# A change to a kernel

A Trainium2 kernel in raw Bass. Each change is traced through the code before it is run; then its result is given, and at the end why.

## The inputs

From the reference program:

~~~python
kernel_name = 'mk_seq_preln_d1_jaxref_r4_4c0f5b'
~~~

The reference program's inputs, by name, type and shape:

~~~text
L0_attn_x: float32 [2, 4096, 256]
L0_attn_Wq: float32 [256, 256]
L0_attn_Wk: float32 [256, 256]
L0_attn_Wv: float32 [256, 256]
L0_attn_Wo: float32 [256, 256]
L0_attn_Wf1: float32 [256, 16]
L0_attn_Wf2: float32 [16, 256]
L0_attn_Wg1: float32 [256, 16]
L0_attn_Wg2: float32 [16, 256]
L0_attn_norm_weight: float32 [256]
L0_ffn_w_q: float32 [256, 2048]
L0_ffn_bn_gamma: float32 [2048]
L0_ffn_bn_beta: float32 [2048]
L0_ffn_keys: float32 [8, 64, 2, 128]
L0_ffn_down_embed: float32 [4096, 256]
L0_ffn_up_embed: float32 [4096, 256]
~~~

## The kernel

This version passes the check below. Parts that the changes do not touch are left out, as marked.

~~~python
import concourse.bass as bass
from concourse import mybir
from contextlib import ExitStack
BATCH, SEQ, E = 2, 4096, 256
HEADS, D = 16, 16
P = 128
TOKENS = BATCH * SEQ
EG = E // P
TILE = 512
SUB = TILE // P
STEPS = SEQ // TILE
LN_EPS = 1e-5
FH, KD, TOPK, KEYS = 8, 128, 8, 64
QG = 2 * FH
QC = QG * KD
SIMS = QG * KEYS
EHI, ELO = 128, 32
CAND = 20
XSCALE = 1024.0
PSCALE = 16384.0
GSCALE = 2.0 ** -24
SMALLEST = 2.0 ** -100
SUBTILES = TOKENS // P
f32 = mybir.dt.float32
f16 = mybir.dt.float16
bf16 = mybir.dt.bfloat16
u32 = mybir.dt.uint32
ALU = mybir.AluOpType
ACT = mybir.ActivationFunctionType
AX = mybir.AxisListType
PP_STEPS = 13
QUAD = 32
UNITS = EG * D
NS = 8
NPROD = 4
LAG = 3
def inner(ap, n):
    if len(ap.shape) == 2:
        return ap.rearrange("p (a o) -> p a o", o=1).broadcast_to([ap.shape[0], ap.shape[1], n])
    return ap.rearrange("p a (b o) -> p a b o", o=1).broadcast_to([*ap.shape, n])
def attention(nc, x, wq, wk, wv, wo, wf1, wf2, wg1, wg2, norm_w, c_ident, c_sel, c_red, c_bm, x1_dram, x2t_dram, cacc):
    x_v = x.rearrange("b (ts p) e -> b p ts e", p=P)
    x1_v = x1_dram.rearrange("(b ts p) e -> b p ts e", b=BATCH, p=P)
    x2t_v = x2t_dram.rearrange("m p k t -> p m k t")
    with ExitStack() as ctx:
        def sb(name, shape, dt=f32):
            return ctx.enter_context(nc.sbuf_tensor(name, shape, dt))
        def ps(name, shape):
            return ctx.enter_context(nc.psum_tensor(name, shape, f32))
        def sem(name):
            return ctx.enter_context(nc.semaphore(name))
        ident = sb("ident", [P, P])
        sel_f = sb("sel_f", [3 * QUAD, 4 * P])
# ... lines 54 to 135 left out
        CARRIES = UNITS // 4
        STACKED = 12 * 16
        def none_before(n):
            return isinstance(n, int) and n == 0
        WLOADS = 13
        def passes(eng, body):
            body(0, True, False)
            with eng.Fori(1, STEPS - 1) as it:
                body(it, False, False)
            body(STEPS - 1, False, True)
        block = ctx.enter_context(nc.Block())
        @block.sync
        def _(sp):
            for dst, src in ((ident[:], c_ident), (sel_f[:], c_sel), (red[:].rearrange("p a b -> p (a b)"), c_red),
                             (bm[:], c_bm)):
                sp.dma_start(dst, src).then_inc(s_wload, 16)
            for dst, src in ((w_q, wq), (w_k, wk), (w_v, wv), (w_o, wo)):
                sp.dma_start(dst[:], src.rearrange("(c p) n -> p c n", p=P)).then_inc(s_wload, 16)
            sp.dma_start(nw[:], norm_w.rearrange("(c p) -> p c", p=P), allow_slow_non_contiguous=True).then_inc(s_wload, 16)
            sp.wait_ge(s_const, 1)
            sp.dma_start(w_low[:, :, 0:16], wf1.rearrange("(c p) n -> p c n", p=P)).then_inc(s_wload, 16)
            sp.dma_start(w_low[:, :, 32:48], wg1.rearrange("(c p) n -> p c n", p=P)).then_inc(s_wload, 16)
            sp.dma_start(w_up[0:16, :], wf2).then_inc(s_wload, 16)
            sp.dma_start(w_up[32:48, :], wg2).then_inc(s_wload, 16)
            def load_in(n, it, b):
                if not none_before(n):
                    sp.wait_ge(s_xn, n)
                sp.dma_start(x_in[:], x_v[b, :, bass.ds(it * SUB, SUB), :]).then_inc(s_xin, 16)
            def load_res(n, it, b):
                if not none_before(n):
                    sp.wait_ge(s_x1, n)
                sp.dma_start(x_res[:], x_v[b, :, bass.ds(it * SUB, SUB), :]).then_inc(s_xres, 16)
            def store(n, it, b):
                sp.wait_ge(s_x2t, n + 1)
                sp.dma_start(x2t_v[:, bass.ds(it * SUB + b * (SEQ // P), SUB), :, :], x2t[:]).then_inc(s_x2st, 16)
                sp.dma_start(x1_v[b, :, bass.ts(it, SUB), :], x1[:]).then_inc(s_x1st, 16)
            def stack(n, b):
                if not (isinstance(n, int) and n < 2):
                    sp.wait_ge(s_vb, (n - 1) * UNITS)
                sp.wait_ge(s_vsplit, n + 1)
                for q in range(4):
                    for part in range(3):
                        sp.dma_start(v_s[b][part * QUAD:(part + 1) * QUAD, q], v_p[q * QUAD:(q + 1) * QUAD, part]).then_inc(s_vs, 16)
            load_in(0, 0, 0)
            load_in(1, 0, 1)
            stack(0, 0)
            def body(it, first, last):
                n = it * 2
                if not last:
                    load_in(n + 2, it + 1, 0)
                load_res(n, it, 0)
                stack(n + 1, 1)
                if not first:
                    store(n - 1, it - 1, 1)
                if not last:
                    load_in(n + 3, it + 1, 1)
                load_res(n + 1, it, 1)
                if not last:
                    stack(n + 2, 0)
                store(n, it, 0)
            passes(sp, body)
            store(2 * STEPS - 1, STEPS - 1, 1)
            sp.wait_ge(s_x1st, 32 * STEPS)
            sp.wait_ge(s_x2st, 32 * STEPS)
        @block.gpsimd
        def _(pool):
            nc.gpsimd.memset(w_low[:], 0.0).then_inc(s_const, 1)
            nc.gpsimd.memset(mhalf[:], -0.5)
            nc.gpsimd.memset(eps[:], LN_EPS)
            for b in range(BATCH):
                nc.gpsimd.memset(carry[b][:], 0.0)
            nc.gpsimd.memset(cacc[:], 0.0)
            nc.gpsimd.memset(x2[:, :, E:E + 1], 1.0)
            pool.drain().then_inc(s_const, 1)
            def head_rstd(n):
                pool.wait_ge(s_var, n + 1)
                nc.gpsimd.tensor_tensor(rstd[:], veps[:], mhalf[:], ALU.pow).then_inc(s_rstd, 1)
            def tail_rstd(n):
                pool.wait_ge(s_var2, n + 1)
                nc.gpsimd.tensor_tensor(rstd2[:], veps2[:], mhalf[:], ALU.pow).then_inc(s_rstd2, 1)
            def heavy(n, b, tail, head):
                for u in range(UNITS):
                    pool.wait_ge(s_scan, n * UNITS + u + 1)
                    if u >= NPROD or not none_before(n):
                        pool.wait_ge(s_red, n * UNITS + u - NPROD + 1)
                    nc.gpsimd.tensor_tensor(prod[:, u % NPROD, :], state[:, u % NS, :], q_s[b][:, u // D, :],
                                            ALU.mult).then_inc(s_prod, 1)
                    if head and u == 1:
                        head_rstd(n + 1)
                    if tail and u == 14:
                        tail_rstd(n - 1)
            head_rstd(0)
            def body(it, first, last):
                heavy(it * 2, 0, not first, True)
                heavy(it * 2 + 1, 1, True, not last)
            passes(pool, body)
            tail_rstd(2 * STEPS - 1)
        @block.scalar
        def _(act):
            def evac(n, b, step, out, func):
                act.wait_ge(s_ppfull, n * PP_STEPS + step + 1)
                nc.scalar.activation(out, pp[(b * PP_STEPS + step) % 2][0:out.shape[0], :], func).then_inc(s_ppfree, 1)
            def turned(n, b):
                for c in range(EG):
                    evac(n, b, c, xt[:, c, :], ACT.Copy)
            def values(n, b):
                if not none_before(n):
                    act.wait_ge(s_vsplit, n)
                for g in range(EG):
                    evac(n, b, 2 + g, v_f[:, g, :], ACT.Copy)
                evac(n, b, 4, low[:], ACT.Copy)
            def query(n, b, g):
                evac(n, b, 5 + g, q_s[b][:, g, :], ACT.Silu)
# ... lines 249 to 255 left out
            def tail_sq(n, g):
                act.wait_ge(s_og, n * EG + g + 1)
                ts = slice(g * TILE, (g + 1) * TILE)
                nc.scalar.activation(sq[:, ts], og[:, ts], ACT.Square).then_inc(s_sq, 1)
            def tail_rms(n):
                act.wait_ge(s_ms, n + 1)
                nc.scalar.activation(sq[:], pm[:].rearrange("p c t -> p (c t)"), ACT.Ln, bias=eps[:, 0:1]).then_inc(s_lns, 1)
                act.wait_ge(s_lns, n + 1)
                nc.scalar.activation(sq[:], sq[:], ACT.Exp, scale=-0.5).then_inc(s_rms, 1)
# ... lines 265 to 294 left out
            def body(it, first, last):
                n = it * 2
                during(n, 0, not first, True)
                during(n + 1, 1, True, not last)
# ... lines 299 to 303 left out
        def _(dve):
# ... lines 305 to 310 left out
            def head_stats(n):
# ... lines 312 to 317 left out
                dve.drain()
                nc.vector.tensor_scalar(veps[:], mv[:, :, 1], LN_EPS, None, ALU.add).then_inc(s_var, 1)
            def head_norm(n):
                dve.wait_ge(s_rstd, n + 1)
# ... lines 322 to 334 left out
            def head_split_rest(n):
                dve.drain()
                nc.vector.tensor_copy(v_p[:, 1], v_r[:])
                dve.drain()
                nc.vector.tensor_tensor(v_p[:, 2], v_r[:], v_p[:, 1], ALU.subtract).then_inc(s_vsplit, 1)
            def tail_gate(n, b, g):
                dve.wait_ge(s_red, n * UNITS + (g + 1) * D)
                dve.wait_ge(s_ppfree, n * PP_STEPS + PP_STEPS)
                nc.vector.tensor_tensor(og[:, g * TILE:(g + 1) * TILE], o_ps[:, g, :], g_s[b][:, g, :], ALU.mult).then_inc(s_og, 1)
            def tail_ogn(n):
                dve.wait_ge(s_rms, n + 1)
                nc.vector.tensor_tensor(og[:], og[:], sq[:], ALU.mult).then_inc(s_ogn, 1)
            def tail_x1(n):
# ... lines 348 to 351 left out
                nc.vector.tensor_tensor(x1[:].rearrange("p s e -> p (s e)"), pm[:].rearrange("p c t -> p (c t)"),
                                        x_res[:].rearrange("p s e -> p (s e)"), ALU.add).then_inc(s_x1, 1)
            def tail_stats(n):
                dve.drain()
# ... lines 356 to 360 left out
                dve.drain()
                nc.vector.tensor_scalar(veps2[:], mv2[:, :, 1], LN_EPS, None, ALU.add).then_inc(s_var2, 1)
            def tail_norm(n):
                dve.wait_ge(s_rstd2, n + 1)
                for s in range(SUB):
                    i = nc.vector.tensor_scalar(x2[:, s, 0:E], x1[:, s, :], mv2[:, s, 0:1], rstd2[:, s:s + 1],
                                                ALU.subtract, ALU.mult)
                i.then_inc(s_x2, 1)
            def tail_low(n):
                dve.wait_ge(s_x2h, n + 1)
                for c in range(EG):
                    i = nc.vector.scalar_tensor_tensor(x2t[:, :, EG + c, :], pm[:, c, :].rearrange("p (s t) -> p s t", t=P), XSCALE,
                                                       x2t[:, :, c, :], ALU.mult, ALU.subtract)
                i.then_inc(s_x2t, 1)
            def tail_cacc(n):
                dve.wait_ge(s_cov, n + 1)
                nc.vector.tensor_tensor(cacc[:], pm[:, :, 0:E + 1], cacc[:], ALU.add).then_inc(s_cacc, 1)
            def kv_mult(n, b, u):
                dve.wait_ge(s_vb, n * UNITS + u + 1)
                if u >= 2 or not none_before(n):
                    dve.wait_ge(s_scan, n * UNITS + u - 1)
                nc.vector.tensor_tensor(kv[:, u % 2, :], vb[u % 2][:], k_s[b][:, u // D, :], ALU.mult).then_inc(s_kv, 1)
            def scan(n, b, u):
# ... lines 384 to 387 left out
                nc.vector.tensor_tensor_scan(state[:, u % NS, :], f_s[b][:, u // D, :], kv[:, u % 2, :],
                                             carry[b][:, u:u + 1], ALU.mult, ALU.add).then_inc(s_scan, 1)
            def save_carry(n, b, j):
                dve.wait_ge(s_scan, n * UNITS + 4 * j + 4)
                u = 4 * j
                nc.vector.tensor_copy(carry[b][:, u:u + 4], state[:, u % NS:u % NS + 4, TILE - 1]).then_inc(s_carry, 1)
# ... lines 394 to 431 left out
            def body(it, first, last):
                heavy(it * 2, 0, not first, True)
                heavy(it * 2 + 1, 1, True, not last)
# ... lines 435 to 447 left out
            def pp_bank(n, b, step):
                if step >= 2 or not none_before(n):
                    pe.wait_ge(s_ppfree, n * PP_STEPS + step - 1)
                return pp[(b * PP_STEPS + step) % 2]
# ... lines 452 to 504 left out
            def spread(n, b, u):
                if u >= 2 or not none_before(n):
                    pe.wait_ge(s_kv, n * UNITS + u - 1)
                nc.tensor.matmul(vb[u % 2][:], sel[:, u % 4, :], v_s[b][:, u % D // 4, u // D, :], start=True,
                                 stop=True).then_inc(s_vb, 1)
# ... lines 510 to 544 left out
            def body(it, first, last):
                heavy(it * 2, 0, not first, True)
                heavy(it * 2 + 1, 1, True, not last)
# ... lines 548 to 557 left out
def fold(nc, fw_q, gamma, beta, keys, down, up, c_ident, c_iota, c_iotac, cacc, res):
    m_w, m_c, ones3, ident, down_t, up_s, iota, iotac, scl = res
    with ExitStack() as ctx:
        def sb(name, shape, dt=f32):
            return ctx.enter_context(nc.sbuf_tensor(name, shape, dt))
        def ps(name, shape):
            return ctx.enter_context(nc.psum_tensor(name, shape, f32))
        def sem(name):
            return ctx.enter_context(nc.semaphore(name))
# ... lines 567 to 577 left out
        cc = sb("cc", [P, EG, E])
# ... lines 579 to 620 left out
        LOADS = 6
        NKEYT = QG // 8
        NWT = QG // 2
        NDT = EG * ELO // 4
        @block.sync
        def _(sp):
            sp.dma_start(stage[:], down.rearrange("(p l) c -> p l c", l=ELO)).then_inc(s_dn, 16)
            sp.dma_start(ident[:], c_ident).then_inc(s_id, 16)
            sp.dma_start(fq[:], fw_q.rearrange("(c p) n -> p c n", p=P)).then_inc(s_ld, 16)
            sp.dma_start(kn[:], keys.rearrange("h k p d -> k h p d")).then_inc(s_ld, 16)
            sp.dma_start(gam[:], gamma.rearrange("(g p) -> p g", p=P), allow_slow_non_contiguous=True).then_inc(s_ld, 16)
            sp.dma_start(bet[:], beta.rearrange("(g p) -> p g", p=P), allow_slow_non_contiguous=True).then_inc(s_ld, 16)
            sp.dma_start(io_f[:], c_iota).then_inc(s_ld, 16)
            sp.dma_start(ioc_f[:], c_iotac).then_inc(s_ld, 16)
            sp.wait_ge(s_de, NDT)
            sp.dma_start(stage[:], up.rearrange("(p l) c -> p l c", l=ELO)).then_inc(s_up, 16)
        @block.gpsimd
        def _(pool):
            nc.gpsimd.memset(mh[:], -0.5).then_inc(s_pw, 1)
            pool.wait_ge(s_pw, 1)
            pool.wait_ge(s_v, 3)
            nc.gpsimd.tensor_tensor(s_bn[:], var[:], mh[:], ALU.pow).then_inc(s_pw, 1)
        @block.scalar
        def _(act):
            for j in range(NDT):
                act.wait_ge(s_de, j + 1)
                c, l4 = j % EG, j // EG
                nc.scalar.activation(down_t[:, 0, c, l4 * 4:l4 * 4 + 4, :].rearrange("p a b -> p (a b)"),
                                     bank[2 + j % 2][:], ACT.Copy).then_inc(s_dh, 1)
            act.wait_ge(s_us, 1)
            nc.scalar.activation(up_s[:, 0], stage[:], ACT.Copy).then_inc(s_uh, 1)
            act.wait_ge(s_ms, 1)
            nc.scalar.activation(m_w[:, 0], mf[:], ACT.Copy).then_inc(s_mh, 1)
# ... lines 654 to 656 left out
            def take(i):
                i.then_inc(s_pe, 1)
                step[0] += 1
            def free():
                if step[0] >= 2:
                    pe.wait_ge(s_ev, step[0] - 1)
                return bank[step[0] % 2]
            def largest(k):
                pe.wait_ge(s_mx, k + 1)
                nc.tensor.transpose(ps_mx[0:1, 0:P], mx[:, 2:3], ident[:]).then_inc(s_mt, 1)
                pe.wait_ge(s_sc, k + 1)
                nc.tensor.matmul(ps_mx[:, 256:258], onesr[:], mx1[:, 2:4], start=True, stop=True).then_inc(s_bc, 1)
# ... lines 669 to 734 left out
        def _(dve):
            step = [0]
            def full():
                dve.wait_ge(s_pe, step[0] + 1)
                step[0] += 1
                return bank[(step[0] - 1) % 2]
# ... lines 741 to 760 left out
            scale(0, stage[:].rearrange("p a b -> p (a b)"))
            nc.vector.tensor_scalar(stage[:], stage[:], scl[:, 0:1], None, ALU.mult).then_inc(s_ds, 1)
            nc.vector.tensor_scalar(mcol[:], cacc[:, :, E], 1.0 / TOKENS, None, ALU.mult).then_inc(s_v, 1)
            for j in range(NKEYT):
                nc.vector.tensor_copy(kt[:, j * 8:j * 8 + 8, :].rearrange("p a b -> p (a b)"), full()[:]).then_inc(s_ev, 1)
            for j in range(NWT):
                nc.vector.tensor_copy(wt[:, j * 2:j * 2 + 2, :].rearrange("p a b -> p (a b)"), full()[:]).then_inc(s_ev, 1)
            for j in range(NDT):
                dve.wait_ge(s_dh, j + 1)
                c, l4 = j % EG, j // EG
                nc.vector.tensor_tensor(down_t[:, 1, c, l4 * 4:l4 * 4 + 4, :].rearrange("p a b -> p (a b)"), bank[2 + j % 2][:],
                                        down_t[:, 0, c, l4 * 4:l4 * 4 + 4, :].rearrange("p a b -> p (a b)"),
                                        ALU.subtract).then_inc(s_dl, 1)
            nc.vector.tensor_copy(mrow[0:1, :], full()[0:1, 0:E]).then_inc(s_ev, 1)
            b = full()
            nc.vector.scalar_tensor_tensor(cc[:], cacc[:, :, 0:E], 1.0 / TOKENS,
                                           b[:, 0:EG * E].rearrange("p (c e) -> p c e", e=E),
                                           ALU.mult, ALU.subtract).then_inc(s_ev, 1)
            dve.drain().then_inc(s_v, 1)
            for j in range(NWT):
# ... lines 781 to 784 left out
            dve.drain()
            nc.vector.tensor_scalar(var[:], var[:], 0.0, LN_EPS, ALU.max, ALU.add).then_inc(s_v, 1)
            nc.vector.tensor_copy(mean[:], full()[:, 0:QG]).then_inc(s_ev, 1)
            dve.wait_ge(s_pw, 2)
            nc.vector.tensor_tensor(s_bn[:], s_bn[:], gam[:], ALU.mult)
# ... lines 790 to 803 left out
            scale(1, mf[:].rearrange("p a b -> p (a b)"))
            nc.vector.tensor_scalar(mf[:], mf[:], scl[:, 2:3], None, ALU.mult).then_inc(s_ms, 1)
            nc.vector.tensor_scalar(cf[:], cf[:], scl[0:3, 2:3], XSCALE, ALU.mult, ALU.mult)
            dve.drain()
# ... lines 808 to 813 left out
            nc.vector.tensor_tensor(c3[:], cr[:], c2[:], ALU.subtract)
            nc.vector.tensor_scalar(m_c[:], c1[:], ident[0:3, 0:1], None, ALU.mult)
            dve.drain()
            nc.vector.scalar_tensor_tensor(m_c[:], c2[:], ident[0:3, 1:2], m_c[:], ALU.mult, ALU.add)
            dve.drain()
            nc.vector.scalar_tensor_tensor(m_c[:], c3[:], ident[0:3, 2:3], m_c[:], ALU.mult, ALU.add)
            nc.vector.memset(ones3[:], 1.0)
            nc.vector.tensor_copy(iota[:].rearrange("p a b -> p (a b)"), io_f[:])
            nc.vector.tensor_copy(iotac[:].rearrange("p a b -> p (a b)"), ioc_f[:])
            dve.wait_ge(s_up, 16)
            scale(2, stage[:].rearrange("p a b -> p (a b)"))
            nc.vector.tensor_scalar(stage[:], stage[:], scl[:, 4:5], None, ALU.mult).then_inc(s_us, 1)
            dve.wait_ge(s_mh, 1)
            nc.vector.tensor_tensor(m_w[:, 1], mf[:], m_w[:, 0], ALU.subtract)
            dve.wait_ge(s_uh, 1)
            nc.vector.tensor_tensor(up_s[:, 1], stage[:], up_s[:, 0], ALU.subtract)
            nc.vector.tensor_scalar(scl[:, 6:7], scl[:, 1:2], 1.0 / XSCALE, None, ALU.mult)
            nc.vector.tensor_scalar(scl[:, 7:8], scl[:, 3:4], 1.0 / XSCALE, None, ALU.mult)
            nc.vector.tensor_scalar(scl[:, 8:9], scl[:, 0:1], GSCALE, None, ALU.mult)
            nc.vector.scalar_tensor_tensor(scl[:, 9:10], scl[:, 1:2], 1.0 / (GSCALE * PSCALE), scl[:, 5:6], ALU.mult, ALU.mult)
def experts(nc, x1_dram, x2t_dram, out, res):
    m_w, m_c, ones3, ident, down_t, up_s, iota, iotac, scl = res
    x1_v = x1_dram.rearrange("(m p) e -> p m e", p=P)
    x2t_v = x2t_dram.rearrange("m p k t -> p m k t")
    with ExitStack() as ctx:
        def sb(name, shape, dt=f32):
            return ctx.enter_context(nc.sbuf_tensor(name, shape, dt))
        def ps(name, shape):
            return ctx.enter_context(nc.psum_tensor(name, shape, f32))
        def sem(name):
            return ctx.enter_context(nc.semaphore(name))
# ... lines 845 to 847 left out
        held = sb("held", [P, 1])
        s8 = sb("s8", [P, QG, TOPK])
        i8 = sb("i8", [P, QG, TOPK], u32)
        ix = sb("ix", [P, FH, TOPK])
        iy = sb("iy", [P, FH, TOPK])
        cand = sb("cand", [P, FH, CAND])
        code = sb("code", [P, FH, CAND])
        top = sb("top", [P, FH, TOPK])
        pos = sb("pos", [P, FH, TOPK], u32)
        posh = sb("posh", [P, FH, TOPK], f16)
        oh = sb("oh", [P, FH, CAND, TOPK], f16)
        ohc = sb("ohc", [P, FH, CAND, TOPK])
        ex = sb("ex", [P, FH, TOPK])
        rs = sb("rs", [P, FH])
        pf = sb("pf", [P, FH * TOPK])
        ph = sb("ph", [P, FH * TOPK], f16)
        ecode = sb("ecode", [P, FH * TOPK])
        ecu = sb("ecu", [P, FH * TOPK], u32)
        ehu = sb("ehu", [P, FH * TOPK], u32)
        elu = sb("elu", [P, FH * TOPK], u32)
        rt = sb("rt", [P, 3, P])
        rtt = sb("rtt", [P, 3, P], f16)
        uh = sb("uh", [P, EHI, P], f16)
        vl = sb("vl", [P, ELO, P], f16)
        gh = [sb(f"gh{i}", [P, ELO, P]) for i in range(2)]
        gp = sb("gp", [P, 2, ELO, P], f16)
        ps_s = ps("ps_s", [P, SIMS])
        ps_h = [ps(f"ps_h{i}", [P, 512]) for i in range(2)]
        ps_a = [ps(f"ps_a{i}", [P, 16, ELO]) for i in range(2)]
        ps_t = ps("ps_t", [P, 512])
        ps_o = ps("ps_o", [P, 512])
        s_xt = [sem(f"e_xt{i}") for i in range(2)]
        s_x1 = [sem(f"e_x1{i}") for i in range(2)]
        s_st = [sem(f"e_st{i}") for i in range(2)]
        s_sim = sem("e_sim")
        s_simu = sem("e_simu")
        s_top = sem("e_top")
        s_exp = sem("e_exp")
        s_oh = sem("e_oh")
        s_ohc = sem("e_ohc")
        s_rt = sem("e_rt")
        s_tr = sem("e_tr")
        s_rtt = sem("e_rtt")
        s_uv = sem("e_uv")
        s_a = sem("e_a")
        s_g = sem("e_g")
        s_h = sem("e_h")
        s_gh = sem("e_gh")
        s_gp = sem("e_gp")
        s_gl = sem("e_gl")
        s_o = sem("e_o")
        s_y = sem("e_y")
        HG = ELO // 4
        AG = P // 16
        def passes(eng, body):
            body(0, True, False)
            with eng.Fori(1, SUBTILES // 2 - 1) as it:
                body(it, False, False)
            body(SUBTILES // 2 - 1, False, True)
        block = ctx.enter_context(nc.Block())
        @block.sync
        def _(sp):
            def load_xt(m, it, i, fresh):
                if not fresh:
                    sp.wait_ge(s_h, (m - 1) * HG)
                sp.dma_start(xt[i][:].rearrange("p a c t -> p (a c t)"), x2t_v[:, bass.ds(m, 1), :, :].rearrange("p m k t -> p (m k t)")).then_inc(s_xt[i], 16)
            def load_x1(m, it, i, fresh):
                if not fresh:
                    sp.wait_ge(s_y, m - 1)
                sp.dma_start(x1[i][:], x1_v[:, bass.ds(m, 1), :].rearrange("p m e -> p (m e)")).then_inc(s_x1[i], 16)
            def store(m, it, i):
                sp.wait_ge(s_y, m + 1)
                sp.dma_start(out[bass.ts(m, P), :], y[i][:]).then_inc(s_st[i], 16)
            load_xt(0, 0, 0, True)
            load_xt(1, 0, 1, True)
            load_x1(0, 0, 0, True)
            load_x1(1, 0, 1, True)
            def body(it, first, last):
                for i in range(2):
                    m = it * 2 + i
                    if not last:
                        load_xt(m + 2, it + 1, i, False)
                    if i == 1 or not first:
                        store(m - 1, it - 1 + i, 1 - i)
                        if i == 0 or not last:
                            load_x1(m + 1, it + i, 1 - i, False)
            passes(sp, body)
            store(SUBTILES - 1, SUBTILES // 2 - 1, 1)
            for i in range(2):
                sp.wait_ge(s_st[i], 16 * (SUBTILES // 2))
        @block.gpsimd
        def _(pool):
            def decode(m):
                pool.wait_ge(s_oh, m + 1)
                nc.gpsimd.tensor_tensor(ohc[:], oh[:], inner(code[:], TOPK), ALU.mult).then_inc(s_ohc, 1)
            def low(m, i):
                for j in range(AG):
                    pool.wait_ge(s_gp, m * AG + j + 1)
                    ts = slice(j * 16, (j + 1) * 16)
                    nc.gpsimd.tensor_tensor(gp[:, 1, :, ts], gh[i][:, :, ts], gp[:, 0, :, ts], ALU.subtract).then_inc(s_gl, 1)
            decode(0)
            decode(1)
            def body(it, first, last):
                for i in range(2):
                    m = it * 2 + i
                    low(m, i)
                    if not last:
                        decode(m + 2)
            passes(pool, body)
        @block.scalar
        def _(act):
            def softmax_exp(m):
                act.wait_ge(s_top, m + 1)
                nc.scalar.activation(ex[:], ex[:], ACT.Exp, scale=scl[:, 7:8]).then_inc(s_exp, 1)
            def turn(m):
                act.wait_ge(s_tr, m + 1)
                nc.scalar.activation(rtt[:].rearrange("p a b -> p (a b)"), ps_t[:, 0:3 * P], ACT.Copy).then_inc(s_rtt, 1)
            def gelu(m, i, fresh):
                if not fresh:
                    act.wait_ge(s_gl, (m - 1) * AG)
                for j in range(HG):
                    act.wait_ge(s_h, m * HG + j + 1)
                    nc.scalar.activation(gh[i][:, 4 * j:4 * j + 4, :].rearrange("p a b -> p (a b)"), ps_h[j % 2][:],
                                         ACT.Gelu_apprx_tanh, scale=scl[:, 6:7]).then_inc(s_gh, 1)
            def high(m, i, fresh, lo, hi):
                if lo == 0 and not fresh:
                    act.wait_ge(s_o, m)
                for j in range(lo, hi):
                    act.wait_ge(s_g, m * AG + j + 1)
                    ts = slice(j * 16, (j + 1) * 16)
                    nc.scalar.activation(gp[:, 0, :, ts], gh[i][:, :, ts], ACT.Copy).then_inc(s_gp, 1)
            gelu(0, 0, True)
            softmax_exp(0)
            turn(0)
            softmax_exp(1)
            def body(it, first, last):
                for i in range(2):
                    m = it * 2 + i
                    high(m, i, first and i == 0, 0, 1)
                    if not (last and i == 1):
                        turn(m + 1)
                    high(m, i, first and i == 0, 1, AG)
                    if not (last and i == 1):
                        gelu(m + 1, 1 - i, first and i == 0)
                    if not last:
                        softmax_exp(m + 2)
            passes(act, body)
        @block.tensor
        def _(pe):
            def sims(m, it, i, fresh):
                pe.wait_ge(s_xt[i], it * 16 + 16)
                if not fresh:
                    pe.wait_ge(s_simu, m)
                for half in range(2):
                    cols = slice(half * 512, (half + 1) * 512)
                    nc.tensor.matmul(ps_s[:, cols], ones3[:], m_c[:, cols], start=True, stop=False)
                    for c in range(EG):
                        nc.tensor.matmul(ps_s[:, cols], xt[i][:, 0, c, :], m_w[:, 0, c, cols], start=False, stop=False)
                        nc.tensor.matmul(ps_s[:, cols], xt[i][:, 0, c, :], m_w[:, 1, c, cols], start=False, stop=False)
                        last = nc.tensor.matmul(ps_s[:, cols], xt[i][:, 1, c, :], m_w[:, 0, c, cols], start=False,
                                                stop=c == EG - 1)
                last.then_inc(s_sim, 1)
            def turn(m):
                pe.wait_ge(s_rt, m + 1)
                for j in range(3):
                    last = nc.tensor.transpose(ps_t[:, j * P:(j + 1) * P], rt[:, j, :], ident[:])
                last.then_inc(s_tr, 1)
            def hidden(m, i):
                for j in range(HG):
                    if not (isinstance(m, int) and m * HG + j < 2):
                        pe.wait_ge(s_gh, m * HG + j - 1)
                    for k in range(4):
                        out_k, l = ps_h[j % 2][:, k * P:(k + 1) * P], 4 * j + k
                        for c in range(EG):
                            nc.tensor.matmul(out_k, down_t[:, 0, c, l, :], xt[i][:, 0, c, :], start=c == 0, stop=False)
                            nc.tensor.matmul(out_k, down_t[:, 0, c, l, :], xt[i][:, 1, c, :], start=False, stop=False)
                            last = nc.tensor.matmul(out_k, down_t[:, 1, c, l, :], xt[i][:, 0, c, :], start=False,
                                                    stop=c == EG - 1)
                    last.then_inc(s_h, 1)
            def weights(m, lo, hi):
                if lo == 0:
                    pe.wait_ge(s_uv, m + 1)
                for j in range(lo, hi):
                    if not (isinstance(m, int) and m * AG + j < 2):
                        pe.wait_ge(s_g, m * AG + j - 1)
                    for t in range(16):
                        last = nc.tensor.matmul(ps_a[j % 2][:, t, :], uh[:, :, j * 16 + t], vl[:, :, j * 16 + t],
                                                start=True, stop=True)
                    last.then_inc(s_a, 1)
            def combine(m, fresh):
                pe.wait_ge(s_gl, m * AG + AG)
                if not fresh:
                    pe.wait_ge(s_y, m)
                for l in range(ELO):
                    nc.tensor.matmul(ps_o[:, 0:E], gp[:, 0, l, :], up_s[:, 0, l, :], start=l == 0, stop=False)
                    nc.tensor.matmul(ps_o[:, 0:E], gp[:, 0, l, :], up_s[:, 1, l, :], start=False, stop=False)
                    last = nc.tensor.matmul(ps_o[:, 0:E], gp[:, 1, l, :], up_s[:, 0, l, :], start=False, stop=l == ELO - 1)
                last.then_inc(s_o, 1)
            sims(0, 0, 0, True)
            hidden(0, 0)
            sims(1, 0, 1, False)
            turn(0)
            def body(it, first, last):
                for i in range(2):
                    m = it * 2 + i
                    weights(m, 0, 2)
                    if not (last and i == 1):
                        turn(m + 1)
                    weights(m, 2, AG)
                    if not last:
                        sims(m + 2, it + 1, i, False)
                    if not (last and i == 1):
                        hidden(m + 1, 1 - i)
                    combine(m, first and i == 0)
            passes(pe, body)
        @block.vector
        def _(dve):
            def route(m):
                dve.wait_ge(s_sim, m + 1)
                nc.vector.memset(held[:], 0.0)
                for g in range(QG):
                    nc.vector.max(s8[:, g, :], ps_s[:, g * KEYS:(g + 1) * KEYS])
                dve.drain()
                for g in range(QG):
                    last = nc.vector.max_index(i8[:, g, :], s8[:, g, :], ps_s[:, g * KEYS:(g + 1) * KEYS])
                last.then_inc(s_simu, 1)
                def pairs(dst, a, b):
                    nc.vector.tensor_tensor(dst[:, :, 0:8], inner(a[:, :, 0], 8), b[:, :, 0:8], ALU.add)
                    nc.vector.tensor_tensor(dst[:, :, 8:12], inner(a[:, :, 1], 4), b[:, :, 0:4], ALU.add)
                    for r in (2, 3):
                        nc.vector.tensor_tensor(dst[:, :, 8 + 2 * r:10 + 2 * r], inner(a[:, :, r], 2), b[:, :, 0:2], ALU.add)
                    nc.vector.tensor_tensor(dst[:, :, 16:20], a[:, :, 4:8], inner(b[:, :, 0], 4), ALU.add)
                pairs(cand, s8[:, 0:FH, :], s8[:, FH:QG, :])
                dve.drain()
                for h in range(FH):
                    nc.vector.max(top[:, h, :], cand[:, h, :])
                nc.vector.tensor_scalar(ix[:], i8[:, 0:FH, :], float(KEYS), None, ALU.mult)
                nc.vector.tensor_copy(iy[:], i8[:, FH:QG, :])
                dve.drain()
                for h in range(FH):
                    nc.vector.max_index(pos[:, h, :], top[:, h, :], cand[:, h, :])
                nc.vector.tensor_tensor(ex[:], top[:], inner(top[:, :, 0], TOPK), ALU.subtract).then_inc(s_top, 1)
                pairs(code, ix[:], iy[:])
                dve.drain()
                nc.vector.tensor_copy(posh[:], pos[:])
                dve.drain()
                nc.vector.tensor_tensor(oh[:], posh[:].rearrange("p h (o k) -> p h o k", o=1).broadcast_to([P, FH, CAND, TOPK]),
                                        iotac[:].rearrange("p (o c) k -> p o c k", o=1).broadcast_to([P, FH, CAND, TOPK]),
                                        ALU.is_equal).then_inc(s_oh, 1)
                dve.wait_ge(s_exp, m + 1)
                nc.vector.tensor_reduce(rs[:], ex[:], AX.X, ALU.add)
                dve.drain()
                nc.vector.reciprocal(rs[:], rs[:])
                dve.drain()
                nc.vector.scalar_tensor_tensor(pf[:].rearrange("p (h k) -> p h k", k=TOPK), ex[:], PSCALE, inner(rs[:], TOPK),
                                               ALU.mult, ALU.mult)
                dve.drain()
                nc.vector.tensor_copy(ph[:], pf[:])
                dve.drain()
                nc.vector.tensor_copy(rt[:, 2, 0:64], ph[:])
                nc.vector.tensor_tensor(rt[:, 2, 64:128], pf[:], ph[:], ALU.subtract)
                dve.wait_ge(s_ohc, m + 1)
                nc.vector.tensor_reduce(ecode[:].rearrange("p (h k) -> p h k", k=TOPK), ohc[:].rearrange("p h c k -> p h k c"),
                                        AX.X, ALU.add)
                dve.drain()
                nc.vector.tensor_copy(ecu[:], ecode[:])
                dve.drain()
                nc.vector.tensor_scalar(ehu[:], ecu[:], 5, None, ALU.logical_shift_right)
                nc.vector.tensor_scalar(elu[:], ecu[:], ELO - 1, None, ALU.bitwise_and)
                dve.drain()
                for part in range(2):
                    nc.vector.tensor_copy(rt[:, 0, part * 64:(part + 1) * 64], ehu[:])
                    last = nc.vector.tensor_copy(rt[:, 1, part * 64:(part + 1) * 64], elu[:])
                dve.drain().then_inc(s_rt, 1)
            def onehots(m, fresh):
                dve.wait_ge(s_rtt, m + 1)
                if not fresh:
                    dve.wait_ge(s_a, m * AG)
                def same(dst, row, n):
                    nc.vector.tensor_tensor(
                        dst.rearrange("p e (a b) -> p e a b", b=16),
                        rtt[:, row:row + 1, :].rearrange("p o (a b) -> p o a b", b=16).broadcast_to([P, n, P // 16, 16]),
                        iota[:, 0:n, :].rearrange("p e (o b) -> p e o b", o=1).broadcast_to([P, n, P // 16, 16]),
                        ALU.is_equal)
                same(vl[:], 1, ELO)
                same(uh[:], 0, EHI)
                dve.drain()
                nc.vector.tensor_tensor(vl[:], vl[:], rtt[:, 2:3, :].broadcast_to([P, ELO, P]), ALU.mult).then_inc(s_uv, 1)
            def gate(m, i):
                dve.wait_ge(s_gh, m * HG + HG)
                ghv = gh[i][:].rearrange("p l t -> p t l")
                for j in range(AG):
                    dve.wait_ge(s_a, m * AG + j + 1)
                    nc.vector.scalar_tensor_tensor(ghv[:, j * 16:(j + 1) * 16, :], ps_a[j % 2][:], scl[:, 8:9],
                                                   ghv[:, j * 16:(j + 1) * 16, :], ALU.mult, ALU.mult).then_inc(s_g, 1)
            def finish(m, it, i, fresh):
                dve.wait_ge(s_o, m + 1)
                dve.wait_ge(s_x1[i], it * 16 + 16)
                if not fresh:
                    dve.wait_ge(s_st[i], it * 16)
                nc.vector.scalar_tensor_tensor(y[i][:], ps_o[:, 0:E], scl[:, 9:10], x1[i][:], ALU.mult, ALU.add).then_inc(s_y, 1)
            route(0)
            onehots(0, True)
            route(1)
            def body(it, first, last):
                for i in range(2):
                    m = it * 2 + i
                    gate(m, i)
                    if i == 1:
                        finish(m - 1, it, 0, first)
                    elif not first:
                        finish(m - 1, it - 1, 1, isinstance(it, int) and it == 1)
                    if not (last and i == 1):
                        onehots(m + 1, False)
                    if not last:
                        route(m + 2)
            passes(dve, body)
            finish(SUBTILES - 1, SUBTILES // 2 - 1, 1, False)
def build(nc, x, wq, wk, wv, wo, wf1, wf2, wg1, wg2, norm_w, fw_q, gamma, beta, keys, down, up,
          c_ident, c_sel, c_red, c_bm, c_iota, c_iotac, out):
    x1_dram = nc.dram_tensor("x1_dram", (TOKENS, E), f32, kind="Internal").ap()
    x2t_dram = nc.dram_tensor("x2t_dram", (SUBTILES, P, 2 * EG, P), f16, kind="Internal").ap()
    with ExitStack() as ctx:
        cacc = ctx.enter_context(nc.sbuf_tensor("cacc", [P, EG, E + 1], f32))
        attention(nc, x, wq, wk, wv, wo, wf1, wf2, wg1, wg2, norm_w, c_ident, c_sel, c_red, c_bm, x1_dram, x2t_dram, cacc)
        def sb(name, shape, dt=f32):
            return ctx.enter_context(nc.sbuf_tensor(name, shape, dt))
        res = (
            sb("m_w", [P, 2, EG, SIMS], f16),
            sb("m_c", [3, SIMS], bf16),
            sb("ones3", [3, P], bf16),
            sb("ident2", [P, P]),
            sb("down_t", [P, 2, EG, ELO, EHI], f16),
            sb("up_s", [P, 2, ELO, E], f16),
            sb("iota", [P, EHI, 16], f16),
            sb("iotac", [P, CAND, TOPK], f16),
            sb("scl", [P, 10]),
        )
        fold(nc, fw_q, gamma, beta, keys, down, up, c_ident, c_iota, c_iotac, cacc, res)
        experts(nc, x1_dram, x2t_dram, out.rearrange("b t e -> (b t) e"), res)
INPUTS = ["L0_attn_x", "L0_attn_Wq", "L0_attn_Wk", "L0_attn_Wv", "L0_attn_Wo", "L0_attn_Wf1", "L0_attn_Wf2", "L0_attn_Wg1",
          "L0_attn_Wg2", "L0_attn_norm_weight", "L0_ffn_w_q", "L0_ffn_bn_gamma", "L0_ffn_bn_beta", "L0_ffn_keys",
          "L0_ffn_down_embed", "L0_ffn_up_embed"]
def constants():
    import numpy as np
    k, m = np.arange(P)[:, None, None], np.arange(P)[None, None, :]
    dv = np.arange(D)[None, :, None]
    row, i = np.arange(3 * QUAD)[:, None, None] % QUAD, np.arange(4)[None, :, None]
    sel = (row // 4 == m // D) & (row % 4 == i)
    red = (k // D == m // D) & (m % D == dv)
    bm = np.arange(P)[:, None] // D == np.arange(P)[None, :] // D
    f = np.float32
    return {
# ... lines 1201 to 1204 left out
        "c_iota": np.tile(np.repeat(np.arange(EHI), 16), (P, 1)).astype(f),
        "c_iotac": np.tile(np.repeat(np.arange(CAND), TOPK), (P, 1)).astype(f),
    }
def kernel(**inputs):
# ... lines 1209 to 1215 left out
    args = [nc.dram_tensor(n, a.shape, mybir.dt.from_np(a.dtype), kind="ExternalInput").ap() for n, a in arrays.items()]
    args.append(nc.dram_tensor("out_x", (BATCH, SEQ, E), f32, kind="ExternalOutput").ap())
# ... lines 1218 to 1221 left out
~~~

## The check

Each version is built for the chip and then run in the instruction-level simulator with its race detector on. The run must end, and the outputs must be finite and agree with the reference within bounds. A version can fail by a data race, a semaphore race, a deadlock, NaN or inf, wrong values, a read of memory that it has not written, or a refusal by the build. The simulator fills memory that was never written with NaN and refuses most reads of bytes that still belong to an earlier tile.

## Change 1, to the kernel above

~~~diff
--- before.py
+++ after.py
@@ -16,6 +16,7 @@
 SIMS = QG * KEYS
 EHI, ELO = 128, 32
 CAND = 20
+TURN_AT = 4
 XSCALE = 1024.0
 PSCALE = 16384.0
 GSCALE = 2.0 ** -24
@@ -38,6 +39,12 @@
     if len(ap.shape) == 2:
         return ap.rearrange("p (a o) -> p a o", o=1).broadcast_to([ap.shape[0], ap.shape[1], n])
     return ap.rearrange("p a (b o) -> p a b o", o=1).broadcast_to([*ap.shape, n])
+def pairs(eng, dst, a, b):
+    eng.tensor_tensor(dst[:, :, 0:8], inner(a[:, :, 0], 8), b[:, :, 0:8], ALU.add)
+    eng.tensor_tensor(dst[:, :, 8:12], inner(a[:, :, 1], 4), b[:, :, 0:4], ALU.add)
+    for r in (2, 3):
+        eng.tensor_tensor(dst[:, :, 8 + 2 * r:10 + 2 * r], inner(a[:, :, r], 2), b[:, :, 0:2], ALU.add)
+    eng.tensor_tensor(dst[:, :, 16:20], a[:, :, 4:8], inner(b[:, :, 0], 4), ALU.add)
 def attention(nc, x, wq, wk, wv, wo, wf1, wf2, wg1, wg2, norm_w, c_ident, c_sel, c_red, c_bm, x1_dram, x2t_dram, cacc):
     x_v = x.rearrange("b (ts p) e -> b p ts e", p=P)
     x1_v = x1_dram.rearrange("(b ts p) e -> b p ts e", b=BATCH, p=P)
@@ -859,6 +866,7 @@
         ohc = sb("ohc", [P, FH, CAND, TOPK])
         ex = sb("ex", [P, FH, TOPK])
         rs = sb("rs", [P, FH])
+        rp = sb("rp", [P, FH])
         pf = sb("pf", [P, FH * TOPK])
         ph = sb("ph", [P, FH * TOPK], f16)
         ecode = sb("ecode", [P, FH * TOPK])
@@ -888,7 +896,11 @@
         s_rt = sem("e_rt")
         s_tr = sem("e_tr")
         s_rtt = sem("e_rtt")
-        s_uv = sem("e_uv")
+        s_v1 = sem("e_v1")
+        s_vp = sem("e_vp")
+        s_u1 = sem("e_u1")
+        s_rs = sem("e_rs")
+        s_ec = sem("e_ec")
         s_a = sem("e_a")
         s_g = sem("e_g")
         s_h = sem("e_h")
@@ -938,21 +950,58 @@
         @block.gpsimd
         def _(pool):
             def decode(m):
+                pool.wait_ge(s_simu, m + 1)
+                nc.gpsimd.tensor_scalar(ix[:], i8[:, 0:FH, :], float(KEYS), None, ALU.mult)
+                nc.gpsimd.tensor_copy(iy[:], i8[:, FH:QG, :])
+                pool.drain()
+                pairs(nc.gpsimd, code, ix[:], iy[:])
+                pool.drain()
                 pool.wait_ge(s_oh, m + 1)
                 nc.gpsimd.tensor_tensor(ohc[:], oh[:], inner(code[:], TOPK), ALU.mult).then_inc(s_ohc, 1)
+            def parts(m, fresh):
+                pool.wait_ge(s_rs, m + 1)
+                nc.gpsimd.tensor_scalar(rp[:], rs[:], PSCALE, None, ALU.mult)
+                pool.drain()
+                nc.gpsimd.tensor_tensor(pf[:].rearrange("p (h k) -> p h k", k=TOPK), ex[:], inner(rp[:], TOPK), ALU.mult)
+                pool.drain()
+                nc.gpsimd.tensor_copy(ph[:], pf[:])
+                pool.drain()
+                if not fresh:
+                    pool.wait_ge(s_tr, m)
+                nc.gpsimd.tensor_copy(rt[:, 2, 0:64], ph[:])
+                nc.gpsimd.tensor_tensor(rt[:, 2, 64:128], pf[:], ph[:], ALU.subtract)
+                pool.wait_ge(s_ec, m + 1)
+                nc.gpsimd.tensor_copy(ecu[:], ecode[:])
+                pool.drain()
+                nc.gpsimd.tensor_scalar(ehu[:], ecu[:], 5, None, ALU.logical_shift_right)
+                nc.gpsimd.tensor_scalar(elu[:], ecu[:], ELO - 1, None, ALU.bitwise_and)
+                pool.drain()
+                for part in range(2):
+                    nc.gpsimd.tensor_copy(rt[:, 0, part * 64:(part + 1) * 64], ehu[:])
+                    nc.gpsimd.tensor_copy(rt[:, 1, part * 64:(part + 1) * 64], elu[:])
+                pool.drain().then_inc(s_rt, 1)
+            def weigh(m):
+                pool.wait_ge(s_v1, m + 1)
+                nc.gpsimd.tensor_tensor(vl[:], vl[:], rtt[:, 2:3, :].broadcast_to([P, ELO, P]), ALU.mult).then_inc(s_vp, 1)
             def low(m, i):
                 for j in range(AG):
                     pool.wait_ge(s_gp, m * AG + j + 1)
                     ts = slice(j * 16, (j + 1) * 16)
                     nc.gpsimd.tensor_tensor(gp[:, 1, :, ts], gh[i][:, :, ts], gp[:, 0, :, ts], ALU.subtract).then_inc(s_gl, 1)
             decode(0)
+            parts(0, True)
+            weigh(0)
             decode(1)
+            parts(1, False)
             def body(it, first, last):
                 for i in range(2):
                     m = it * 2 + i
                     low(m, i)
+                    if not (last and i == 1):
+                        weigh(m + 1)
                     if not last:
                         decode(m + 2)
+                        parts(m + 2, False)
             passes(pool, body)
         @block.scalar
         def _(act):
@@ -1026,7 +1075,8 @@
                     last.then_inc(s_h, 1)
             def weights(m, lo, hi):
                 if lo == 0:
-                    pe.wait_ge(s_uv, m + 1)
+                    pe.wait_ge(s_u1, m + 1)
+                    pe.wait_ge(s_vp, m + 1)
                 for j in range(lo, hi):
                     if not (isinstance(m, int) and m * AG + j < 2):
                         pe.wait_ge(s_g, m * AG + j - 1)
@@ -1050,89 +1100,62 @@
             def body(it, first, last):
                 for i in range(2):
                     m = it * 2 + i
-                    weights(m, 0, 2)
+                    if not last:
+                        sims(m + 2, it + 1, i, False)
+                    weights(m, 0, TURN_AT)
                     if not (last and i == 1):
                         turn(m + 1)
-                    weights(m, 2, AG)
-                    if not last:
-                        sims(m + 2, it + 1, i, False)
+                    weights(m, TURN_AT, AG)
                     if not (last and i == 1):
                         hidden(m + 1, 1 - i)
                     combine(m, first and i == 0)
             passes(pe, body)
         @block.vector
         def _(dve):
-            def route(m):
+            def route(m, fresh):
+                if not fresh:
+                    dve.wait_ge(s_rt, m)
                 dve.wait_ge(s_sim, m + 1)
                 nc.vector.memset(held[:], 0.0)
                 for g in range(QG):
                     nc.vector.max(s8[:, g, :], ps_s[:, g * KEYS:(g + 1) * KEYS])
                 dve.drain()
+                pairs(nc.vector, cand, s8[:, 0:FH, :], s8[:, FH:QG, :])
                 for g in range(QG):
                     last = nc.vector.max_index(i8[:, g, :], s8[:, g, :], ps_s[:, g * KEYS:(g + 1) * KEYS])
                 last.then_inc(s_simu, 1)
-                def pairs(dst, a, b):
-                    nc.vector.tensor_tensor(dst[:, :, 0:8], inner(a[:, :, 0], 8), b[:, :, 0:8], ALU.add)
-                    nc.vector.tensor_tensor(dst[:, :, 8:12], inner(a[:, :, 1], 4), b[:, :, 0:4], ALU.add)
-                    for r in (2, 3):
-                        nc.vector.tensor_tensor(dst[:, :, 8 + 2 * r:10 + 2 * r], inner(a[:, :, r], 2), b[:, :, 0:2], ALU.add)
-                    nc.vector.tensor_tensor(dst[:, :, 16:20], a[:, :, 4:8], inner(b[:, :, 0], 4), ALU.add)
-                pairs(cand, s8[:, 0:FH, :], s8[:, FH:QG, :])
-                dve.drain()
                 for h in range(FH):
                     nc.vector.max(top[:, h, :], cand[:, h, :])
-                nc.vector.tensor_scalar(ix[:], i8[:, 0:FH, :], float(KEYS), None, ALU.mult)
-                nc.vector.tensor_copy(iy[:], i8[:, FH:QG, :])
-                dve.drain()
+                dve.drain()
+                nc.vector.tensor_tensor(ex[:], top[:], inner(top[:, :, 0], TOPK), ALU.subtract).then_inc(s_top, 1)
                 for h in range(FH):
                     nc.vector.max_index(pos[:, h, :], top[:, h, :], cand[:, h, :])
-                nc.vector.tensor_tensor(ex[:], top[:], inner(top[:, :, 0], TOPK), ALU.subtract).then_inc(s_top, 1)
-                pairs(code, ix[:], iy[:])
                 dve.drain()
                 nc.vector.tensor_copy(posh[:], pos[:])
-                dve.drain()
+                dve.wait_ge(s_exp, m + 1)
+                nc.vector.tensor_reduce(rs[:], ex[:], AX.X, ALU.add)
+                dve.drain()
+                nc.vector.reciprocal(rs[:], rs[:]).then_inc(s_rs, 1)
                 nc.vector.tensor_tensor(oh[:], posh[:].rearrange("p h (o k) -> p h o k", o=1).broadcast_to([P, FH, CAND, TOPK]),
                                         iotac[:].rearrange("p (o c) k -> p o c k", o=1).broadcast_to([P, FH, CAND, TOPK]),
                                         ALU.is_equal).then_inc(s_oh, 1)
-                dve.wait_ge(s_exp, m + 1)
-                nc.vector.tensor_reduce(rs[:], ex[:], AX.X, ALU.add)
-                dve.drain()
-                nc.vector.reciprocal(rs[:], rs[:])
-                dve.drain()
-                nc.vector.scalar_tensor_tensor(pf[:].rearrange("p (h k) -> p h k", k=TOPK), ex[:], PSCALE, inner(rs[:], TOPK),
-                                               ALU.mult, ALU.mult)
-                dve.drain()
-                nc.vector.tensor_copy(ph[:], pf[:])
-                dve.drain()
-                nc.vector.tensor_copy(rt[:, 2, 0:64], ph[:])
-                nc.vector.tensor_tensor(rt[:, 2, 64:128], pf[:], ph[:], ALU.subtract)
+            def experts_of(m):
                 dve.wait_ge(s_ohc, m + 1)
                 nc.vector.tensor_reduce(ecode[:].rearrange("p (h k) -> p h k", k=TOPK), ohc[:].rearrange("p h c k -> p h k c"),
-                                        AX.X, ALU.add)
-                dve.drain()
-                nc.vector.tensor_copy(ecu[:], ecode[:])
-                dve.drain()
-                nc.vector.tensor_scalar(ehu[:], ecu[:], 5, None, ALU.logical_shift_right)
-                nc.vector.tensor_scalar(elu[:], ecu[:], ELO - 1, None, ALU.bitwise_and)
-                dve.drain()
-                for part in range(2):
-                    nc.vector.tensor_copy(rt[:, 0, part * 64:(part + 1) * 64], ehu[:])
-                    last = nc.vector.tensor_copy(rt[:, 1, part * 64:(part + 1) * 64], elu[:])
-                dve.drain().then_inc(s_rt, 1)
-            def onehots(m, fresh):
+                                        AX.X, ALU.add).then_inc(s_ec, 1)
+            def same(dst, row, n):
+                return nc.vector.tensor_tensor(
+                    dst.rearrange("p e (a b) -> p e a b", b=16),
+                    rtt[:, row:row + 1, :].rearrange("p o (a b) -> p o a b", b=16).broadcast_to([P, n, P // 16, 16]),
+                    iota[:, 0:n, :].rearrange("p e (o b) -> p e o b", o=1).broadcast_to([P, n, P // 16, 16]),
+                    ALU.is_equal)
+            def onehot_low(m, fresh):
                 dve.wait_ge(s_rtt, m + 1)
                 if not fresh:
                     dve.wait_ge(s_a, m * AG)
-                def same(dst, row, n):
-                    nc.vector.tensor_tensor(
-                        dst.rearrange("p e (a b) -> p e a b", b=16),
-                        rtt[:, row:row + 1, :].rearrange("p o (a b) -> p o a b", b=16).broadcast_to([P, n, P // 16, 16]),
-                        iota[:, 0:n, :].rearrange("p e (o b) -> p e o b", o=1).broadcast_to([P, n, P // 16, 16]),
-                        ALU.is_equal)
-                same(vl[:], 1, ELO)
-                same(uh[:], 0, EHI)
-                dve.drain()
-                nc.vector.tensor_tensor(vl[:], vl[:], rtt[:, 2:3, :].broadcast_to([P, ELO, P]), ALU.mult).then_inc(s_uv, 1)
+                same(vl[:], 1, ELO).then_inc(s_v1, 1)
+            def onehot_high(m):
+                same(uh[:], 0, EHI).then_inc(s_u1, 1)
             def gate(m, i):
                 dve.wait_ge(s_gh, m * HG + HG)
                 ghv = gh[i][:].rearrange("p l t -> p t l")
@@ -1146,9 +1169,12 @@
                 if not fresh:
                     dve.wait_ge(s_st[i], it * 16)
                 nc.vector.scalar_tensor_tensor(y[i][:], ps_o[:, 0:E], scl[:, 9:10], x1[i][:], ALU.mult, ALU.add).then_inc(s_y, 1)
-            route(0)
-            onehots(0, True)
-            route(1)
+            route(0, True)
+            experts_of(0)
+            onehot_low(0, True)
+            route(1, False)
+            onehot_high(0)
+            experts_of(1)
             def body(it, first, last):
                 for i in range(2):
                     m = it * 2 + i
@@ -1158,9 +1184,13 @@
                     elif not first:
                         finish(m - 1, it - 1, 1, isinstance(it, int) and it == 1)
                     if not (last and i == 1):
-                        onehots(m + 1, False)
+                        onehot_low(m + 1, False)
                     if not last:
-                        route(m + 2)
+                        route(m + 2, False)
+                    if not (last and i == 1):
+                        onehot_high(m + 1)
+                    if not last:
+                        experts_of(m + 2)
             passes(dve, body)
             finish(SUBTILES - 1, SUBTILES // 2 - 1, 1, False)
 def build(nc, x, wq, wk, wv, wo, wf1, wf2, wg1, wg2, norm_w, fw_q, gamma, beta, keys, down, up,
~~~

### Trace

1. The hunks, in order.
   - `TURN_AT = 4` and a module-level `pairs(eng, dst, a, b)` are added.
   - `rp` [P, FH] is added, 32 bytes per partition.
   - Semaphore `s_uv` goes. `s_v1`, `s_vp`, `s_u1`, `s_rs` and `s_ec` come.
   - Pool: `decode` also builds `ix`, `iy` and `code`. `parts` builds `rp`, `pf`, `ph`, `ecu`, `ehu`, `elu` and `rt`. `weigh` multiplies `vl`.
   - PE: `weights` waits on `s_u1` and `s_vp`. `sims(m + 2)` moves ahead of `weights(m)`, and `turn` moves to after group 4.
   - DVE: `route` is reordered and waits on `s_rt`. `experts_of`, `onehot_low` and `onehot_high` are split out.

2. Space grows by 32 bytes only, so no sum is needed. `rp` is written in `parts` by the `tensor_scalar` from `rs`, then drained, then read.

3. Prologue, can it stall?
   - PE runs `sims(0)` and `hidden(0)`. DVE `route(0, True)` reaches `s_top` = 1. Act does `gelu(0)`, then `softmax_exp(0)`, giving `s_exp` = 1.
   - DVE raises `s_rs` and `s_oh` to 1. Pool `decode(0)` gives `s_ohc` = 1, and `experts_of(0)` gives `s_ec` = 1.
   - `parts(0, True)` drains into `s_rt` = 1. PE, after `sims(1)` with `s_simu` at 1, runs `turn(0)`. Act copies `rtt`, and `onehot_low(0)` gives `s_v1` = 1.
   - `weigh(0)` follows. `route(1)` finds `s_rt` = 1 and `s_sim` = 2, and `softmax_exp(1)` comes after Act's `turn(0)`. `onehot_high(0)`, `decode(1)`, `experts_of(1)` and `parts(1)` complete with `s_tr` = 1. Nothing stalls.

4. Body m=0.
   - `sims(2)` needs `s_simu` >= 2, met by `route(1)`. Its load needs `s_h` >= 8, met by `hidden(0)`.
   - `weights(0, 0, 4)` needs `s_u1` and `s_vp` at 1, and for j=3 `s_g` >= 2. `gate(0)` supplies that from `s_a` alone.
   - `turn(1)` needs `s_rt` = 2, met. Act has passed `high(0..1)` and takes `turn(1)`.
   - DVE `onehot_low(1)` needs `s_a` >= 8. `route(2)` needs `s_rt` >= 2, `s_sim` >= 3, and `s_exp` >= 3 after `gelu(1)`, which needs only `hidden(1)`.
   - Pool runs `low(0)`, `weigh(1)`, `decode(2)` and `parts(2)`, the last with `s_tr` >= 2. No cycle appears.

5. Middle trip m=4. `sims(6)` wants `s_simu` >= 6, which `route(5)` gave before `onehot_high(4)`. Its load waits `s_h` >= 40, from `hidden(4)` in body 3. On Sync, `store(2)` stands ahead of that load and waits `s_y` >= 3. `finish(2)` follows `gate(3)`, which PE's `weights(3)` has already fed. The earlier place of `sims` is therefore reachable.

6. Last trip, m=62 and 63. `sims`, `route`, `decode`, `parts` and `experts_of` stop under `if not last`. `weigh(63)`, `onehot_low(63)` and `onehot_high(63)` run at i=0. Pool finished `parts(63)` at m=61, so `turn(63)` has its `s_rt` = 64. The counts match.

7. Is `rtt` overwritten while it is still read? Act's `turn(m + 1)` follows `high(m, ..., 0, 1)`, which waits for `s_g` from `gate(m)`. That needs `s_a`, and `weights(m)` waited on both `s_u1` and `s_vp`. All three readers of `rtt` are done. The same chain protects `ps_t`.

8. `vl` and `uh`: `dve.wait_ge(s_a, m * AG)` in `onehot_low` covers the last matmul of the previous subtile, and `onehot_high` comes later on DVE. `weigh` waits on `s_v1`, and PE waits on `s_vp`. This closes.

9. `ex`, `rs`, `i8`, `oh` and `ecode` are now read by Pool. `dve.wait_ge(s_rt, m)` opens `route(m)`, and `pool.drain().then_inc(s_rt, 1)` follows all of Pool's reads for m-1. `ohc` is rewritten by `decode(m)` only after `parts(m-1)` waited on `s_ec` = m. `rt` is guarded by `pool.wait_ge(s_tr, m)`.

10. Pool operands: all are in SBUF, none in PSUM. Chained steps have drains, as around `pairs(nc.gpsimd, code, ...)`, `ecu` and `ehu`. `tensor_scalar` with `logical_shift_right` and `bitwise_and` on u32 moves to Pool. The Trainium skill does not say whether Pool takes these on 32-bit integers, so a refusal stays possible.

11. DVE inside `route`, dependence by dependence.
    - `s8`: `max`, then `dve.drain()`, then `pairs` and `max_index`. Closed.
    - `cand`: `pairs(nc.vector, cand, ...)` writes it in five instructions. Next come sixteen `max_index` into `i8`, with `last.then_inc(s_simu, 1)`. Then `nc.vector.max(top[:, h, :], cand[:, h, :])` reads it.
    - The old text had `dve.drain()` between `pairs(cand...)` and that `max`. The new text has none, and DVE waits on no semaphore there. The drain after `s8` precedes the write, and the next drain follows the read.
    - `top`: a drain precedes `ex` and the `pos` loop. Closed.
    - `pos`: a drain precedes `posh`. `posh` and `rs` share the drain after `tensor_reduce`. Closed.

12. Does distance order the `cand` read? "VectorE: DVE Perf Modes" in the Trainium skill says a same-engine read after write is not made safe by the pipeline flush, and that a semaphore or one intervening op removed the stale data in its measurement. Sixteen ops intervene, so the values would probably be right on silicon. That is an observation about timing, not an ordering edge. The Trainium skill's PSUM page makes the increment a completion signal, but no DVE wait consumes `s_simu` here. `save_carry` even waits on DVE's own `s_scan` for the same kind of dependence. A detector that asks for an edge finds none at `route(0)`.

13. PSUM banks: `ps_s` is rewritten only after `s_simu`. `ps_a` keeps its `s_g` waits across the new split at 4. No bank clash is added.

14. Weighing: cross-engine ordering and liveness hold on the printed lines. The one open edge is `cand`, written by `pairs` and read by `max` with the former drain gone. It is present on every route, from the first one. The 32-bit bit operations on Pool come second, as a possible refusal. The forecast is a data race report on `cand`, tempered by the sixteen intervening instructions.

Verdict before the run: it fails with a data race (chance of passing: 38 in 100).

### Result

The version was refused by the build.

~~~text
AssertionError: tensor_scalar on nc.gpsimd: op0=logical_shift_right and op1=bypass must each be one of bypass, add, subtract, mult, max, min, is_equal, is_gt, is_ge, is_le, is_lt, the Pool engine's TENSOR_SCALAR op set (neuron-cc: NCC_IXCG966 "Instruction engine check failed (Pool)"; a bit-vector op pair is a Vector-engine-only form there, NCC_IBIR766). not_equal and the bit-vector ops run on nc.vector.tensor_scalar; divide, pow, mod and abs_max on neither engine's tensor_scalar
  line 1217, in build: experts(nc, x1_dram, x2t_dram, out.rearrange("b t e -> (b t) e"), res)
  line 950, in experts: @block.gpsimd
  line 992, in _: parts(0, True)
  line 976, in parts: nc.gpsimd.tensor_scalar(ehu[:], ecu[:], 5, None, ALU.logical_shift_right)
~~~

## Trying a fix

Step 10 named this refusal as possible. The message rejects `logical_shift_right` by 5 from `ecu` into `ehu`; `bitwise_and` with `ELO - 1` would follow. Both, with the `ecu` conversion, return to DVE inside `experts_of`, before `s_ec`. Pool keeps the `rt` copies.

~~~diff
--- before.py
+++ after.py
@@ -972,9 +972,4 @@
                 nc.gpsimd.tensor_tensor(rt[:, 2, 64:128], pf[:], ph[:], ALU.subtract)
                 pool.wait_ge(s_ec, m + 1)
-                nc.gpsimd.tensor_copy(ecu[:], ecode[:])
-                pool.drain()
-                nc.gpsimd.tensor_scalar(ehu[:], ecu[:], 5, None, ALU.logical_shift_right)
-                nc.gpsimd.tensor_scalar(elu[:], ecu[:], ELO - 1, None, ALU.bitwise_and)
-                pool.drain()
                 for part in range(2):
                     nc.gpsimd.tensor_copy(rt[:, 0, part * 64:(part + 1) * 64], ehu[:])
@@ -1143,5 +1138,11 @@
                 dve.wait_ge(s_ohc, m + 1)
                 nc.vector.tensor_reduce(ecode[:].rearrange("p (h k) -> p h k", k=TOPK), ohc[:].rearrange("p h c k -> p h k c"),
-                                        AX.X, ALU.add).then_inc(s_ec, 1)
+                                        AX.X, ALU.add)
+                dve.drain()
+                nc.vector.tensor_copy(ecu[:], ecode[:])
+                dve.drain()
+                nc.vector.tensor_scalar(ehu[:], ecu[:], 5, None, ALU.logical_shift_right)
+                nc.vector.tensor_scalar(elu[:], ecu[:], ELO - 1, None, ALU.bitwise_and)
+                dve.drain().then_inc(s_ec, 1)
             def same(dst, row, n):
                 return nc.vector.tensor_tensor(
~~~

Vector runs both bit operations, and the drain's increment of `s_ec` follows both results. The wait on `s_rt` at the start of `route(m, False)` protects `ehu` and `elu` from overwriting Pool's unfinished reads. Each subtile still adds one to `s_ec`, and no space is added. The main remaining risk is the `cand` read in `route`, which has sixteen instructions but no drain after its write; the refusal stopped the build before the detector could judge it. Chance of passing: 66 in 100.

The patched version failed with a data race.

~~~text
RaceCondition: Single-core race (core 0)
READ(cand) without proper synchronization with prior op WRITE(cand) which is DVE instruction #1871, but this READ is only synchronized with DVE instructions through #1870.
Prior Instruction I-8985 : DVE TensorTensor out=[dt.float32@cand_set:[[160, 128], [20, 8], [1, 8]]] in=[dt.float32@s8_set:[[128, 128], [8, 8], [0, 8]], dt.float32@s8_set+64:[[128, 128], [1, 64]]] op=AluOpType.add 
Current Instruction I-9006 : DVE Max out=[dt.float32@top_set:[[64, 128], [1, 8]]] in=[dt.float32@cand_set:[[160, 128], [1, 20]]] 
~~~

### A second try, on top of the first

The first fault is gone: the build now accepts the kernel, and the race that it hid shows. Steps 11 and 12 of the trace named it. Prior I-8985 is the first addition of `pairs(nc.vector, cand, ...)`, with out `cand` [20, 8] by [1, 8]; it is DVE instruction #1871. Current I-9006 is the first `nc.vector.max(top[:, h, :], cand[:, h, :])`. Five additions and sixteen `max_index` account for the distance of 21. The read is synchronized only through #1870, so the drain after `s8` covers none of the `cand` writes. Change 1 removed the drain between these writes and the read. The repair needs one there again. Placed after the `max_index` loop, it keeps the new order and covers all five additions. The other printed chains in `route`, `experts_of`, `decode` and `parts` have their drains.

~~~diff
--- before.py
+++ after.py
@@ -1120,4 +1120,5 @@
                     last = nc.vector.max_index(i8[:, g, :], s8[:, g, :], ps_s[:, g * KEYS:(g + 1) * KEYS])
                 last.then_inc(s_simu, 1)
+                dve.drain()
                 for h in range(FH):
                     nc.vector.max(top[:, h, :], cand[:, h, :])
~~~

The new drain completes every write of `cand` before the first `max` reads it, in each `route`. It changes no semaphore count and no space, and it waits only for earlier DVE work, so it can close no cycle. Later dependences on `top`, `pos`, `posh` and `rs` already have drains. What remains is a fault between engines that this early report hid, chiefly on `vl`, `rtt` or `rt`; their waits appear closed. Chance of passing: 87 in 100.

The patched version passed the check.

The run confirms that the build takes the bit operations on DVE and that the drain orders `cand`; no other fault was reported, and the patched version was not run on a chip. The patch cures both faults. It gives up part of Pool's share of the split: the `ecu` conversion, the shift and the mask are again DVE work, while the rest of `parts`, with `decode` and `weigh`, stays on Pool. The drain also makes `max` wait for all sixteen `max_index`.

## Why change 1 failed

The deciding rule comes from the build's message: an op that Vector's `tensor_scalar` takes need not be in Pool's set, and bit-vector ops are not. Before the change these lines stood on `nc.vector`.

The second fault has its own rule: a DVE read of what DVE wrote needs a drain, or a wait that covers the write, between the two. The page "VectorE: DVE Perf Modes" of the Trainium skill says that the pipeline flush does not make such a read safe. The race detector asked for that edge although twenty instructions stood between the write and the read that it names. Before the change, the `dve.drain()` right after `pairs(cand, ...)` supplied it.

On a chip. The build refuses this version, so no program exists and nothing reaches a chip.

The trace in hindsight. Step 10 was at the right place: it named both bit ops as moved to Pool and called a refusal possible. It left the point open, and step 14 ranked it second. The old code gave a hint, since both ops had stood on `nc.vector`; knowing Pool's op set would have settled it. A refusal comes before any simulation, so the race, though real for the detector, was met later.

Steps 11, 12 and 14 chose `cand`, and the first try's run bears them out: with the refusal gone, the detector reported that read. The sixteen instructions between did not satisfy it, as step 12 expected, and the patched version adds a `dve.drain()` there. The forecast was wrong only about which fault would come first. Step 4 says that `gate(0)` supplies `s_g` from `s_a` alone, which is not exact: `gate` first waits for `s_gh` >= 8, which `gelu(0)` supplies, so its finding of no cycle is unaffected.

To carry over. When an instruction moves from Vector to Pool, check each of its ALU ops against the op set that Pool's form accepts, bit-vector ops above all, before weighing any race, because a build refusal is met first. Then weigh the races all the same: a refusal can hide one, and to the race detector, instructions that merely stand between a write and its read are no substitute for a drain or a wait on the writer's increment.
